# A change to a kernel

A Trainium2 kernel in raw Bass. Each change is traced through the code before it is run; then its result is given, and at the end why.

## The inputs

From the reference program:

~~~python
kernel_name = 'mk_decoder_postln_d2_seqx_r8_086ed8'
~~~

The reference program's inputs, by name, type and shape:

~~~text
x: float32 [32, 56, 128]
ctx_1024: float32 [32, 1500, 128]
L0_attn_wq: float32 [128, 128]
L0_attn_bq: float32 [128]
L0_attn_wk: float32 [128, 128]
L0_attn_bk: float32 [128]
L0_attn_wv: float32 [128, 128]
L0_attn_bv: float32 [128]
L0_attn_wo: float32 [128, 128]
L0_attn_bo: float32 [128]
L0_xattn_Wk: float32 [128, 128]
L0_xattn_Wv: float32 [128, 128]
L0_xattn_bv: float32 [128]
L0_xattn_Wq: float32 [128, 128]
L0_xattn_bq: float32 [128]
L0_xattn_Wo: float32 [128, 128]
L0_xattn_bo: float32 [128]
L0_ffn_w_up: float32 [8, 512, 128]
L0_ffn_w_down: float32 [8, 128, 512]
L0_ffn_b_up: float32 [8, 512]
L0_ffn_b_down: float32 [8, 128]
L0_ffn_w_router: float32 [8, 128]
L1_attn_ln_g: float32 [128]
L1_attn_ln_b: float32 [128]
L1_attn_mix_w: float32 [128, 1, 3]
L1_attn_mix_b: float32 [128]
L1_attn_Wi: float32 [128, 128]
L1_attn_bi: float32 [128]
L1_attn_Wsin: float32 [128, 32]
L1_attn_bsin: float32 [32]
L1_attn_Wd: float32 [128, 32]
L1_attn_bd: float32 [32]
L1_attn_Wsel: float32 [128, 32]
L1_attn_bsel: float32 [32]
L1_attn_Wso: float32 [32, 128]
L1_attn_bso: float32 [128]
L1_attn_Wg: float32 [128, 128]
L1_attn_bg: float32 [128]
L1_attn_Wout: float32 [128, 128]
L1_attn_bout: float32 [128]
L1_xattn_ln_gamma: float32 [128]
L1_xattn_ln_beta: float32 [128]
L1_xattn_w_q: float32 [128, 1024]
L1_xattn_w_kv: float32 [128, 2048]
L1_xattn_w_out: float32 [1024, 128]
L1_xattn_b_out: float32 [128]
L1_xattn_gate: float32 [1]
L1_ffn_shared_gate: float32 [256, 128]
L1_ffn_shared_up: float32 [256, 128]
L1_ffn_shared_down: float32 [128, 256]
L1_ffn_gate_w: float32 [8, 128, 256]
L1_ffn_up_w: float32 [8, 128, 256]
L1_ffn_down_w: float32 [8, 256, 128]
L1_ffn_router_w: float32 [8, 128]
L1_ffn_routing_bias: float32 [8]
~~~

## The kernel

This version passes the check below. Parts that the changes do not touch are left out, as marked.

~~~python
from contextlib import ExitStack
import numpy as np
import concourse.bass as bass
from concourse import mybir
fp32 = mybir.dt.float32
fp32r = mybir.dt.float32r
u32 = mybir.dt.uint32
fp16 = mybir.dt.float16
ALU = mybir.AluOpType
ACT = mybir.ActivationFunctionType
AX = mybir.AxisListType
B, S, D = 32, 56, 128
SP = 64
PAIRS = B // 2
# ... lines 15 to 17 left out
CT = CB * S
C, KT, KP = 1500, 12, 125
CP = KT * 128
H0, DH0, WIN = 16, 8, 32
H1, DH1 = 16, 64
E, U0, I1 = 8, 512, 256
EPS = 1e-5
NEG = -1.0e30
def this(i, n=1, per=1):
    return i * per + (per + n)
def last(i, n=1, per=1):
    return i * per + n
class Core:
    def __init__(self, nc, ctx, dram):
        self.nc, self.ctx, self.dram = nc, ctx, dram
        self.used = []
    def sb(self, ctx, name, shape, dt=fp32):
        return ctx.enter_context(self.nc.sbuf_tensor(name, shape, dt))
    def sem(self, ctx, name):
        handle = ctx.enter_context(self.nc.semaphore(name))
        self.used.append(handle.num)
        return handle
# ... lines 40 to 49 left out
def setup_phase(k):
    nc, d = k.nc, k.dram
    with ExitStack() as ctx:
# ... lines 53 to 57 left out
        psum = ctx.enter_context(nc.psum_tensor("setup_psum", [128, 8, 512], fp32))
# ... lines 59 to 61 left out
        def _(sp):
            for name, dst in k.loads:
                sp.dma_start(dst, d[name]).then_inc(k.weights_loaded, 16)
            sp.dma_start(k.x_feat[:, :, :], d["xT"]).then_inc(x_loaded, 16)
            sp.wait_ge(pads_zeroed, 1)
            for h in range(2):
                sp.dma_start(k.x_tok[h * SP:h * SP + S, :, :], d["x_pairs"][h]).then_inc(x_loaded, 16)
            sp.wait_ge(x_loaded, 3 * 16)
# ... lines 70 to 131 left out
def open_sems(engine, per, *sems):
    for s in sems:
        engine.sem_inc(s, per)
class Tail:
    def __init__(self, k, ctx, tag, inner=None, router=None, final=False, per=None):
        sem = lambda name: k.sem(ctx, f"{tag}_{name}")
# ... lines 138 to 145 left out
        self.r_ready = sem("r_ready")
# ... lines 147 to 154 left out
        self.feat_stored = sem("feat_stored")
# ... lines 156 to 167 left out
        if router is not None:
# ... lines 169 to 171 left out
            self.logits_kept = sem("logits_kept")
        self.out = self.xn2 if inner else self.xn
        self.out_ready = self.xn2_ready if inner else self.xn_ready
    def open_vector(self, dve):
        open_sems(dve, self.per, self.r_ready, self.moments_ready, self.mean_var_ready, self.xn_ready)
        if self.inner:
            open_sems(dve, self.per, self.moments2_ready, self.mean_var2_ready, self.xn2_ready)
        if self.router is not None:
            open_sems(dve, self.per, self.logits_kept)
# ... lines 181 to 188 left out
    def open_scalar(self, act):
        open_sems(act, self.per, self.feat_stored)
        if self.router is not None:
            open_sems(act, self.per, self.xnT_kept)
    def vector_moments(self, dve, i, p):
        nc = self.k.nc
        dve.wait_ge(self.r_ready, this(i, p + 1, self.per))
        nc.vector.bn_stats(self.moments[:, p, :], self.r[:, p, :]).then_inc(self.moments_ready, 1)
        dve.wait_ge(self.moments_ready, this(i, p + 1, self.per))
        dve.sem_inc(self.aggregating, 1)
# ... lines 199 to 207 left out
    def vector_normalise(self, dve, i, p):
        nc = self.k.nc
        dve.wait_ge(self.rstd_ready, this(i, p + 1, self.per))
        if self.final:
            nc.vector.tensor_scalar(self.k.x_tok[:, bass.ds(i * self.per + p, 1), :], self.r[:, p:p + 1, :],
                                    self.mean_var[:, p, 0:1], self.rstd[:, p, :], ALU.subtract, ALU.mult)\
                .then_inc(self.xn_ready, 1)
            return
        if not self.inner:
            dve.wait_ge(self.xnT_ready, last(i, p + 1, self.per))
        dve.wait_ge(self.tok_stored, last(i, p + 1, self.per))
        nc.vector.tensor_scalar(self.xn[:, p, :], self.r[:, p, :], self.mean_var[:, p, 0:1],
                                self.rstd[:, p, :], ALU.subtract, ALU.mult).then_inc(self.xn_ready, 1)
    def vector_inner_moments(self, dve, i, p):
# ... lines 222 to 225 left out
        dve.sem_inc(self.aggregating, 1)
# ... lines 227 to 241 left out
    def pool_store(self, pool, i, p):
        pool.wait_ge(self.xn_ready, this(i, p + 1, self.per))
        pool.sem_inc(self.storing, 1)
        pool.tensor_copy(self.k.x_tok[:, bass.ds(i * self.per + p, 1), :], self.xn[:, p:p + 1, :])\
            .then_inc(self.tok_stored, 1)
    def tensor_transpose(self, pe, i, p, bank):
        pe.wait_ge(self.out_ready, this(i, p + 1, self.per))
        pe.transpose(bank, self.out[:, p, :], self.k.ident[:, :]).then_inc(self.xnT_ready, 1)
    def scalar_store(self, act, i, p, bank):
        k = self.k
        act.wait_ge(self.xnT_ready, this(i, p + 1, self.per))
        if self.router is not None:
            act.wait_ge(self.logits_ready, last(i, self.per, self.per) if p == 0 else this(i, p, self.per))
            k.nc.scalar.activation(self.xnT[:, :], bank, ACT.Copy).then_inc(self.xnT_kept, 1)
        src = bank.rearrange("p (b s) -> p b s", b=2)[:, :, 0:S]
        dst = k.x_feat[:, bass.ds(2 * (i * self.per + p), 2), :]
        if self.inner:
            gain, bias = self.inner
            k.nc.scalar.activation(dst, src, ACT.Identity, bias=bias, scale=gain)\
                .then_inc(self.feat_stored, 1)
        else:
            k.nc.scalar.activation(dst, src, ACT.Copy).then_inc(self.feat_stored, 1)
    def tensor_logits(self, pe, i, p, bank):
        pe.wait_ge(self.xnT_kept, this(i, p + 1, self.per))
        pe.matmul(bank, self.xnT[:, :], self.router[:, :], start=True, stop=True).then_inc(self.logits_ready, 1)
    def vector_logits(self, dve, i, p, bank):
        dve.wait_ge(self.logits_ready, this(i, p + 1, self.per))
        self.k.nc.vector.tensor_copy(self.k.logits[:, bass.ds(i * self.per + p, 1), :],
                                     bank.unsqueeze(1)).then_inc(self.logits_kept, 1)
class PairSteps:
    PER = 2
    def __init__(self, **lag):
        self.lag = lag
        self.fill = -(-max(lag.values()) // self.PER) * self.PER
    def count(self, i, s, lag):
        pairs = s - lag + 1
        if isinstance(i, int):
            pairs = max(min(pairs, PAIRS - i * self.PER), -i * self.PER)
        return this(i, pairs, self.PER)
    def pair(self, i, s, stage):
        d = s - self.lag[stage]
        if isinstance(i, int) and not 0 <= i * self.PER + d < PAIRS:
            return None
        return i + d // self.PER, d % self.PER
    def run(self, engine, step):
        PER = self.PER
        for s in range(self.fill):
            step(s // PER, s % PER)
        with engine.Fori(self.fill // PER, PAIRS // PER) as i:
            for s in range(PER):
                step(i, s)
        for s in range(PAIRS, PAIRS + max(self.lag.values())):
            step(s // PER, s % PER)
def self_attention_phase(k):
    nc = k.nc
    HP = H0 // 2
    steps = PairSteps(project=0, scores=1, transpose=2, attend=3, output=4, norm=5)
    PER, pair, n = steps.PER, steps.pair, steps.count
    with ExitStack() as ctx:
        t = Tail(k, ctx, "sa", per=PER)
        sem = lambda name: k.sem(ctx, "sa_" + name)
# ... lines 303 to 316 left out
        psum = ctx.enter_context(nc.psum_tensor("sa_psum", [128, 8, 512], fp32))
# ... lines 318 to 320 left out
        xbo_ready, keys_ready, scores_ready = sem("xbo_ready"), sem("keys_ready"), sem("scores_ready")
        masked, max_ready, shifted = sem("masked"), sem("max_ready"), sem("shifted")
        exp_ready, sum_ready, rinv_ready = sem("exp_ready"), sem("sum_ready"), sem("rinv_ready")
        prT_ready, prT_kept = sem("prT_ready"), sem("prT_kept")
        o_ready, o_kept, oT_ready, oT_kept, y_ready = sem("o_ready"), sem("o_kept"), sem("oT_ready"), sem("oT_kept"), sem("y_ready")
        block = ctx.enter_context(nc.Block())
        @block.sync
        def _(sp):
            for name, dst in k.late_loads:
                sp.dma_start(dst, k.dram[name]).then_inc(late_weights_loaded, 16)
            for p in range(2):
                sp.dma_start(k.ctxT[:, p, :, :], k.dram["ctxT"][2 * p:2 * p + 2, :, :].rearrange("b d c -> d b c"))\
                    .then_inc(k.ctxT_loaded[p], 16)
                sp.dma_start(k.ctxN[:, p, :, :], k.dram["ctxP"][2 * p:2 * p + 2, :, :, :].rearrange("b q t d -> q b (t d)"))\
                    .then_inc(k.ctxN_loaded[p], 16)
            sp.wait_ge(late_weights_loaded, 16 * len(k.late_loads))
        @block.gpsimd
        def _(pool):
            open_sems(pool, PER, xbo_ready, keys_ready)
            t.open_pool(pool)
            def step(i, s):
# ... lines 342 to 345 left out
                if at:
                    j, p = at
                    pool.wait_ge(k_kept, this(j, p + 1, PER))
                    pool.wait_ge(scores_ready, last(j, p + 1, PER))
# ... lines 350 to 355 left out
                if at:
                    j, p = at
                    pool.wait_ge(t.r_ready, last(j, p + 1, PER))
# ... lines 359 to 365 left out
        def _(pe):
            open_sems(pe, PER, kq_ready, v_ready, scores_ready, prT_ready, o_ready, oT_ready, y_ready)
            t.open_tensor(pe)
            pe.wait_ge(qs_zeroed, 1)
            def step(i, s):
                at = pair(i, s, "project")
                if at:
                    j, p = at
                    x = k.x_feat[:, bass.ds(2 * (j * PER + p), 2), :]
# ... lines 375 to 377 left out
                at = pair(i, s, "scores")
                if at:
# ... lines 380 to 383 left out
                    for half in range(2):
                        for hh in range(2):
                            done = nc.tensor.matmul(psum[half * SP:(half + 1) * SP, hh, 0:8 * S], qs[:, p, half, :],
                                                    kexp[:, p, half, hh * 8:(hh + 1) * 8, :], start=True, stop=True)
                    done.then_inc(scores_ready, 1)
                at = pair(i, s, "output")
                if at:
                    j, p = at
                    pe.wait_ge(o_kept, this(j, p + 1, PER))
                    pe.wait_ge(t.r_ready, this(j, p, PER))
                    nc.tensor.transpose(psum[:, 7, 0:128], on[:, p, :], k.ident[:, :]).then_inc(oT_ready, 1)
                at = pair(i, s, "transpose")
                if at:
                    j, p = at
                    pe.wait_ge(exp_ready, this(j, p + 1, PER))
# ... lines 399 to 405 left out
                    for half in range(2):
                        done = nc.tensor.matmul(psum[0:2 * S, 2, half * D:(half + 1) * D],
                                                xdup[:, p, half, :, :], k.wvT0[:, :], start=True, stop=True)
                    done.then_inc(v_ready, 1)
                at = pair(i, s, "norm")
                if at:
                    pe.wait_ge(oT_kept, n(i, s, 4))
                    pe.wait_ge(t.r_ready, n(i, s, 5))
                    t.tensor_transpose(pe, *at, psum[:, 7, 256:384])
                at = pair(i, s, "output")
                if at:
                    j, p = at
                    pe.wait_ge(oT_kept, this(j, p + 1, PER))
                    pe.wait_ge(t.feat_stored, n(i, s, 5))
# ... lines 420 to 422 left out
                if at:
# ... lines 424 to 427 left out
                    for half in range(2):
                        for hp in range(HP):
                            done = nc.tensor.matmul(psum[half * SP:(half + 1) * SP, 6, hp * 16:(hp + 1) * 16],
                                                    prT[:, p, hp, half * SP:(half + 1) * SP],
                                                    vexp[:, p, half, hp * 16:(hp + 1) * 16], start=True, stop=True)
                    done.then_inc(o_ready, 1)
            steps.run(pe, step)
        @block.vector
        def _(dve):
            open_sems(dve, PER, masked, max_ready, shifted, sum_ready, rinv_ready, o_kept, v_kept)
            t.open_vector(dve)
            dve.memset(qs[:, :, :, :], 0.0).then_inc(qs_zeroed, 1)
            def step(i, s):
                at = pair(i, s, "norm")
                if at:
                    t.vector_normalise(dve, *at)
                at = pair(i, s, "scores")
                if at:
                    j, p = at
                    dve.wait_ge(scores_ready, this(j, p + 1, PER))
                    dve.wait_ge(exp_ready, last(j, p + 1, PER))
# ... lines 449 to 453 left out
                    nc.vector.reduce_max(mx[:, p, :], sm[:, p, :, :], AX.X).then_inc(max_ready, 1)
                    dve.wait_ge(max_ready, this(j, p + 1, PER))
# ... lines 456 to 459 left out
                if at:
                    j, p = at
                    dve.wait_ge(exp_ready, this(j, p + 1, PER))
                    nc.vector.reduce_sum(rs[:, p, :], pr[:, p, :, :], AX.X).then_inc(sum_ready, 1)
                    dve.wait_ge(sum_ready, this(j, p + 1, PER))
                    nc.vector.reciprocal(rinv[:, p, :], rs[:, p, :]).then_inc(rinv_ready, 1)
# ... lines 466 to 471 left out
                at = pair(i, s, "output")
                if at:
# ... lines 474 to 476 left out
                    nc.vector.tensor_tensor(t.r[:, p, :], psum[:, 7, 128:256], xbo[:, p, :], ALU.add)\
                        .then_inc(t.r_ready, 1)
                    t.vector_moments(dve, j, p)
                at = pair(i, s, "attend")
                if at:
                    j, p = at
                    dve.wait_ge(rinv_ready, this(j, p + 1, PER))
# ... lines 484 to 489 left out
            steps.run(dve, step)
        @block.scalar
        def _(act):
            open_sems(act, PER, exp_ready, prT_kept, oT_kept, k_kept, q_kept, xdup_ready)
            t.open_scalar(act)
            act.wait_ge(qs_zeroed, 1)
            def step(i, s):
                at = pair(i, s, "project")
                if at:
# ... lines 499 to 503 left out
                    act.wait_ge(scores_ready, last(j, p + 1, PER))
                    nc.scalar.activation(qs[:, p, :, 0:S], psum[:, 3, 2 * S:4 * S].rearrange("p (b s) -> p b s", b=2),
                                         ACT.Identity, bias=k.bq0_scaled[:, :], scale=DH0 ** -0.5).then_inc(q_kept, 1)
                at = pair(i, s, "output")
                if at:
# ... lines 509 to 511 left out
                    nc.scalar.activation(oT[:, p, :], psum[:, 7, 0:128], ACT.Identity, bias=k.bv0[:, :])\
                        .then_inc(oT_kept, 1)
                at = pair(i, s, "scores")
                if at:
                    j, p = at
                    act.wait_ge(v_ready, last(j, p + 1, PER))
                    nc.scalar.activation(xdup[:, p, :, :, :], k.x_feat[:, bass.ds(2 * (j * PER + p), 2), :]
                                         .unsqueeze(2).to_broadcast([128, 2, 2, S]), ACT.Copy).then_inc(xdup_ready, 1)
                at = pair(i, s, "transpose")
                if at:
# ... lines 522 to 524 left out
                    nc.scalar.activation(prT[:, p, :, :].rearrange("p (a h) s -> p a (h s)", a=2),
                                         psum[0:2 * S, 4:6, :], ACT.Copy).then_inc(prT_kept, 1)
                at = pair(i, s, "norm")
                if at:
                    t.scalar_store(act, *at, psum[:, 7, 256:384])
                at = pair(i, s, "scores")
                if at:
                    j, p = at
                    act.wait_ge(shifted, this(j, p + 1, PER))
                    act.wait_ge(prT_ready, last(j, p + 1, PER))
                    act.wait_ge(sum_ready, last(j, p + 1, PER))
                    nc.scalar.activation(pr[:, p, :, :], sm[:, p, :, :], ACT.Exp).then_inc(exp_ready, 1)
            steps.run(act, step)
# ... lines 538 to 544 stand in the diff
        sem = lambda name: k.sem(ctx, "ca_" + name)
        qp = k.sb(ctx, "ca_qp", [128, 2, S])
        qk = k.sb(ctx, "ca_qk", [128, 2, 2, SP])
        ctxT, ctxN, ctxT_loaded, ctxN_loaded = k.ctxT, k.ctxN, k.ctxT_loaded, k.ctxN_loaded
        pr = k.sb(ctx, "ca_pr", [128, 2, CP])
        prT = k.sb(ctx, "ca_prT", [128, 2, KT, 128])
        negmax = k.sb(ctx, "ca_negmax", [128, 2, 1])
        rs = k.sb(ctx, "ca_rs", [128, 2, 1])
        rinv = k.sb(ctx, "ca_rinv", [128, 2, 1])
        xb = k.sb(ctx, "ca_xb", [128, 2, D])
# ... lines 555 to 561 stand in the diff
        prT_ready, even_kept, odd_kept = sem("prT_ready"), sem("even_kept"), sem("odd_kept")
        pv_ready, o_kept, oT_ready, oT_kept, y_ready, xb_ready = (
            sem("pv_ready"), sem("o_kept"), sem("oT_ready"), sem("oT_kept"), sem("y_ready"), sem("xb_ready"))
        k.used += k.context_semaphores
        block = ctx.enter_context(nc.Block())
        @block.sync
# ... lines 568 to 574 stand in the diff
            def load_N(i, p):
                sp.wait_ge(pv_ready, last(i, p + 1, PER))
                sp.dma_start(ctxN[:, p, :, :],
                             k.dram["ctxP"][bass.ds(4 * i + 2 * p, 2), :, :, :].rearrange("b q t d -> q b (t d)"))\
                    .then_inc(ctxN_loaded[p], 16)
            for p in range(PER):
                load_T(1, p)
            with sp.Fori(1, PAIRS // PER - 1) as i:
                for p in range(PER):
                    load_T(i + 1, p)
                    load_N(i, p)
            for p in range(PER):
                load_N(PAIRS // PER - 1, p)
        @block.gpsimd
        def _(pool):
            open_sems(pool, PER, xb_ready)
            t.open_pool(pool)
            def step(i, s):
                at = pair(i, s, "norm")
                if at:
                    t.pool_store(pool, *at)
                at = pair(i, s, "values")
                if at:
                    j, p = at
                    pool.wait_ge(t.r_ready, last(j, p + 1, PER))
                    pool.tensor_tensor(xb[:, p:p + 1, :], k.x_tok[:, bass.ds(j * PER + p, 1), :],
                                       k.cross_row[:, :].unsqueeze(1), ALU.add).then_inc(xb_ready, 1)
                at = pair(i, s, "output")
                if at:
                    t.pool_rstd(pool, *at)
            steps.run(pool, step)
        @block.tensor
        def _(pe):
            open_sems(pe, PER, qp_ready, qk_ready, scores_ready, pv_ready, oT_ready, y_ready)
            open_sems(pe, 3 * PER, prT_ready)
            t.open_tensor(pe)
            pe.wait_ge(qk_zeroed, 1)
            def transposes(j, p, r):
                for c in range(4):
                    kt = 4 * r + c
                    done = nc.tensor.transpose(psum[:, 4 + r % 2, c * 128:(c + 1) * 128],
# ... lines 616 to 622 stand in the diff
                                                ctxN[:, p, half, kt * D:(kt + 1) * D],
                                                start=(kt == 0), stop=(kt == KT - 1))
                return done
            def step(i, s):
                at = pair(i, s, "project")
                if at:
# ... lines 629 to 635 stand in the diff
                if at:
                    j, p = at
                    pe.wait_ge(qk_kept, this(j, p + 1, PER))
                    pe.wait_ge(ctxT_loaded[p], (j + 1) * 16)
                    pe.wait_ge(exp_ready, this(j, p, PER))
                    for c in range(4):
                        for half in range(2):
# ... lines 643 to 648 stand in the diff
                    pe.wait_ge(o_kept, this(j, p + 1, PER))
                    pe.wait_ge(qp_kept, n(i, s, 0))
# ... lines 651 to 669 stand in the diff
                    pe.wait_ge(ctxN_loaded[p], (j + 1) * 16)
                    pe.wait_ge(even_kept, this(j, 2 * p + 2, 2 * PER))
# ... lines 672 to 677 stand in the diff
                    pe.wait_ge(qp_kept, this(j, p + 1, PER))
                    pe.wait_ge(oT_kept, n(i, s, 4))
                    pe.wait_ge(t.feat_stored, n(i, s, 5))
                    nc.tensor.matmul(psum[:, 7, 0:2 * S], k.wk0x[:, :], qp[:, :, :], start=True, stop=True)\
# ... lines 682 to 688 stand in the diff
                    pe.wait_ge(oT_kept, this(j, p + 1, PER))
                    pe.wait_ge(qk_kept, n(i, s, 0))
                    pe.wait_ge(t.feat_stored, n(i, s, 5))
                    nc.tensor.matmul(psum[:, 7, 128:256], oT[:, p, :], k.value_out0[:, :], start=True, stop=True)\
                        .then_inc(y_ready, 1)
                at = pair(i, s, "transpose")
                if at:
# ... lines 696 to 719 stand in the diff
                    dve.wait_ge(qp_ready, this(j, p + 1, PER))
# ... lines 721 to 732 stand in the diff
                    dve.wait_ge(prT_ready, this(j, 3 * p + 1, 3 * PER))
# ... lines 734 to 739 stand in the diff
                    dve.wait_ge(y_ready, this(j, p + 1, PER))
                    dve.wait_ge(xb_ready, this(j, p + 1, PER))
                    nc.vector.scalar_tensor_tensor(t.r[:, p, :], psum[:, 7, 128:256], rinv[:, p, :], xb[:, p, :],
                                                   ALU.mult, ALU.add).then_inc(t.r_ready, 1)
                    t.vector_moments(dve, j, p)
                at = pair(i, s, "transpose")
                if at:
                    j, p = at
# ... lines 748 to 770 stand in the diff
        def _(act):
            open_sems(act, PER, exp_ready, odd_kept, o_kept, qk_kept, oT_kept)
            t.open_scalar(act)
            act.wait_ge(qk_zeroed, 1)
            def step(i, s):
                at = pair(i, s, "output")
                if at:
                    j, p = at
                    act.wait_ge(oT_ready, this(j, p + 1, PER))
                    act.wait_ge(y_ready, last(j, p + 1, PER))
                    nc.scalar.activation(oT[:, p, :], psum[:, 7, 0:128], ACT.Copy).then_inc(oT_kept, 1)
                at = pair(i, s, "transpose")
                if at:
                    j, p = at
                    act.wait_ge(prT_ready, this(j, 3 * p + 2, 3 * PER))
                    act.wait_ge(pv_ready, last(j, p + 1, PER))
                    nc.scalar.activation(prT[:, p, 4:8, :].rearrange("p a b -> p (a b)"), psum[:, 5, :],
                                         ACT.Copy).then_inc(odd_kept, 1)
# ... lines 789 to 794 stand in the diff
                    act.wait_ge(max_ready, this(j, p + 1, PER))
                    act.wait_ge(prT_ready, last(j, 3 * p + 3, 3 * PER))
# ... lines 797 to 809 stand in the diff
                    act.wait_ge(pv_ready, this(j, p + 1, PER))
                    act.wait_ge(oT_ready, last(j, p + 1, PER))
                    nc.scalar.activation(o_tok[:, p, :], psum[:, 6, 0:128], ACT.Copy).then_inc(o_kept, 1)
            steps.run(act, step)
def routing_phase(k, layer):
    nc = k.nc
    with ExitStack() as ctx:
        sem = lambda name: k.sem(ctx, f"route{layer}_{name}")
        sb = lambda name, shape, dt=fp32: k.sb(ctx, f"route{layer}_{name}", shape, dt)
        best = sb("best", [128, PAIRS, 8])
        index_u = sb("index_u", [128, PAIRS, 8], u32)
        index = sb("index", [128, PAIRS, 2])
        gap, e2, total, inv, w2 = (sb(x, [128, PAIRS, 1]) for x in ("gap", "e2", "total", "inv", "w2"))
        hot = sb("hot", [128, PAIRS, E])
        first = sb("first", [128, PAIRS, E])
        biased = sb("biased", [128, PAIRS, E])
        step_done, exp_ready, biased_ready, gap_ready = sem("step_done"), sem("exp_ready"), sem("biased_ready"), sem("gap_ready")
        fold_loaded = [sem("query_key_loaded"), sem("value_out_loaded")]
        fold_ready, fold_kept = sem("fold_ready"), sem("fold_kept")
        psum = ctx.enter_context(nc.psum_tensor(f"route{layer}_psum", [128, 8, 512], fp32))
# ... lines 830 to 844 left out
        def _(sp):
            if layer == 0:
                for x, (name, dst) in enumerate(fold_loads):
                    sp.dma_start(dst[:, :, :], k.dram[name]).then_inc(fold_loaded[x // 2], 16)
                return
            for name, loads in k.expert_loads.items():
                for array, dst in loads:
                    sp.dma_start(dst, k.dram[array]).then_inc(loaded[name], 16)
        wide = lambda v: v.to_broadcast([128, PAIRS, E])
        experts = k.expert_index[:, :].unsqueeze(1).to_broadcast([128, PAIRS, E])
# ... lines 855 to 868 left out
        def _(dve):
# ... lines 870 to 875 left out
            values = k.logits
            if layer == 1:
                nc.vector.tensor_tensor(biased[:, :, :], k.logits[:, :, :],
                                        k.router_bias_row1[:, :].unsqueeze(1).to_broadcast([128, PAIRS, E]),
                                        ALU.add).then_inc(biased_ready, 1)
                dve.wait_ge(exp_ready, 1)
                values = first
            for g in range(PAIRS):
                last_max = nc.vector.max(best[:, g, :], values[:, g, :])
            step(last_max)
            for g in range(PAIRS):
                last_index = nc.vector.max_index(index_u[:, g, :], best[:, g, :], values[:, g, :])
            step(last_index)
            step(nc.vector.tensor_copy(index[:, :, :], index_u[:, :, 0:2]))
            if layer == 0:
                nc.vector.tensor_tensor(gap[:, :, :], best[:, :, 1:2], best[:, :, 0:1], ALU.subtract).then_inc(gap_ready, 1)
                dve.wait_ge(exp_ready, 1)
# ... lines 893 to 927 left out
        def _(act):
            if layer == 1:
                act.wait_ge(biased_ready, 1)
                nc.scalar.activation(first[:, :, :], biased[:, :, :], ACT.Sigmoid).then_inc(exp_ready, 1)
            else:
                act.wait_ge(gap_ready, 1)
                nc.scalar.activation(e2[:, :, :], gap[:, :, :], ACT.Exp).then_inc(exp_ready, 1)
            for name, (source, high, low) in k.parts.items():
                split_ready(act, name)
                for e in range(NE):
                    nc.scalar.activation(high[:, e], source[:, e], ACT.Copy).then_inc(high_kept[name], 1)
            for g in range(FOLDS):
# ... lines 940 to 942 left out
                nc.scalar.activation(dst[:, h:h + 4, :], psum[:, g, :].rearrange("p (h n) -> p h n", h=4), ACT.Copy)\
                    .then_inc(fold_kept, 1)
def expert_phase(k, layer):
# ... lines 946 to 949 left out
    with ExitStack() as ctx:
# ... lines 951 to 954 left out
        sem = lambda name: k.sem(ctx, f"{tag}_{name}")
        sb = lambda name, shape, dt=fp32: k.sb(ctx, f"{tag}_{name}", shape, dt)
# ... lines 957 to 963 left out
        part = sb("part", [128, 2, CT])
        acc = sb("acc", [128, CB, S])
        mixed = sb("mixed", [128, CB, SP])
        psum = ctx.enter_context(nc.psum_tensor(f"{tag}_psum", [128, 8, 512], fp32))
# ... lines 968 to 992 left out
        def _(pool):
# ... lines 994 to 998 left out
            def chunk(i, tail, first=False, end=False):
                pool.wait_ge(spread_ready, last(i, E, E))
                pool.tensor_copy(wc[:, :, :], k.expert_weights[:, bass.ds(i * CK, CK), :]).then_inc(wc_ready, 1)
# ... lines 1002 to 1027 left out
        def _(sp):
            if not final:
                return
            with sp.Fori(0, CHUNKS) as i:
                sp.wait_ge(t.xn_ready, n(i, CK - 1))
                for h in range(2):
                    sp.dma_start(k.out[bass.ds(i * CB, CB), :, :].rearrange("(g h) s d -> h s g d", h=2)[h],
                                 k.x_tok[h * SP:h * SP + S, bass.ds(i * CK, CK), :]).then_inc(out_stored, 16)
            sp.wait_ge(out_stored, CHUNKS * 2 * 16)
        @block.tensor
        def _(pe):
# ... lines 1039 to 1048 left out
            def chunk(i, tail, first=False, end=False):
                x = (x_hi[:, :], x_lo[:, :])
                def spread_weights(e):
                    if e >= 2:
                        pe.wait_ge(spread_kept, this(i, e - 1, E))
                    if not first:
                        if 0 <= e - 3 < CK:
                            pe.wait_ge(t.r_ready, last(i, e - 2, CK))
# ... lines 1057 to 1072 left out
                def project(e):
                    pe.wait_ge(part_ready, slot(i, e))
                    if not first and not final and 0 <= e - 3:
                        pe.wait_ge(t.feat_stored, last(i, min(e - 2, CK), CK))
# ... lines 1077 to 1085 left out
                if not first:
                    pe.wait_ge(t.r_ready, last(i, 0, CK))
# ... lines 1088 to 1097 left out
            def tail(i, e, at, after=False):
                if at == 0 and 0 <= e - 1 < CK:
                    if e == 1:
                        pe.wait_ge(acc_ready, this(i, NE - 1, NE - 1))
                    if after:
                        pe.wait_ge(spread_kept, this(i, E, E))
                        if e >= 3:
                            pe.wait_ge(t.r_ready, this(i, e - 2, CK))
# ... lines 1106 to 1109 left out
                if at == 2 and 0 <= e - 3 < CK and not final:
                    if after:
                        pe.wait_ge(part_ready, this(i, NE, NE))
                        if e >= 5:
                            pe.wait_ge(t.feat_stored, this(i, e - 4, CK))
# ... lines 1115 to 1119 left out
        def _(dve):
# ... lines 1121 to 1140 left out
            def chunk(i, tail, first=False, end=False):
# ... lines 1142 to 1163 left out
                def weigh(e):
# ... lines 1165 to 1183 left out
                    elif e < E:
                        dve.wait_ge(spread_kept, this(i, e + 1, E))
                        nc.vector.tensor_tensor(part[:, e % 2, :], src, spread[:, e % 3, :], ALU.mult).then_inc(part_ready, 1)
                    else:
                        nc.vector.tensor_copy(part[:, e % 2, :], src).then_inc(part_ready, 1)
# ... lines 1189 to 1204 left out
            def tail(i, e, at, after=False):
                p = e - 1
                if at == 1 and 0 <= p < CK:
                    dve.wait_ge(y_ready, n(i, p))
                    nc.vector.tensor_tensor(t.r[:, p:p + 1, :], psum[:, 6 + e % 2, 0:128].unsqueeze(1),
                                            k.x_tok[:, bass.ds(i * CK + p, 1), :], ALU.add).then_inc(t.r_ready, 1)
# ... lines 1211 to 1223 left out
        def _(act):
# ... lines 1225 to 1229 left out
            def x_high(i):
                act.wait_ge(up_ready, last(i, NT, NT) if layer == 0 else last(i, 2 * NT, 2 * NT))
                nc.scalar.activation(x_hi[:, :].rearrange("p (b s) -> p b s", b=CB), k.x_feat[:, bass.ds(i * CB, CB), :],
                                     ACT.Copy).then_inc(x_hi_ready, 1)
            x_high(0)
            def chunk(i, tail, first=False, end=False):
                def high(u):
# ... lines 1237 to 1240 left out
                    nc.scalar.activation(hid_hi[:, e % 2, j, :], hid[:, u % HR, :], ACT.Copy).then_inc(hi_ready, 1)
# ... lines 1242 to 1277 left out
def state_space_phase(k):
    nc = k.nc
    N1 = 32
    with ExitStack() as ctx:
        sem = lambda name: k.sem(ctx, "ss_" + name)
        sb = lambda name, shape: k.sb(ctx, "ss_" + name, shape)
# ... lines 1284 to 1293 left out
        psum = ctx.enter_context(nc.psum_tensor("ss_psum", [128, 8, 512], fp32))
        zeroed, h_ready, xb_ready, xb2_ready = sem("zeroed"), sem("h_ready"), sem("xb_ready"), sem("xb2_ready")
        step_done, proj_ready, act_ready = sem("step_done"), sem("proj_ready"), sem("act_ready")
        state_out_ready, out_ready, r_ready = sem("state_out_ready"), sem("out_ready"), sem("r_ready")
# ... lines 1298 to 1300 left out
        xT_ready, feat_stored, tok_stored = sem("xT_ready"), sem("feat_stored"), sem("tok_stored")
# ... lines 1302 to 1469 left out
def cross_attention_phase(k):
    nc = k.nc
    W = C // 3
# ... lines 1473 to 1482 left out
    NR = 3
# ... lines 1484 to 1494 left out
    with ExitStack() as ctx:
        t = Tail(k, ctx, "xa", router=k.router1, per=1)
        sem = lambda name: k.sem(ctx, "xa_" + name)
        sb = lambda name, shape, dt=fp32: k.sb(ctx, "xa_" + name, shape, dt)
        q_full = sb("q_full", [128, 2, S, H1])
        q_hi, q_lo = sb("q_hi", [128, 2, S, H1], fp32r), sb("q_lo", [128, 2, S, H1], fp32r)
        ctxT, ctxP = sb("ctxT", [128, C]), sb("ctxP", [128, CP])
# ... lines 1502 to 1506 left out
        negmax, rs, rinv = sb("negmax", [128, 2, 1]), sb("rs", [128, 2, 1]), sb("rinv", [128, 2, 1])
# ... lines 1508 to 1511 left out
        psum = ctx.enter_context(nc.psum_tensor("xa_psum", [128, 8, 512], fp32))
        ctxT_loaded, ctxP_loaded = sem("ctxT_loaded"), sem("ctxP_loaded")
        top_spread, top_ready, unit_ready, scale_ready = sem("top_spread"), sem("top_ready"), sem("unit_ready"), sem("scale_ready")
        q_ready, q_kept, q_hi_ready, q_lo_ready = sem("q_ready"), sem("q_kept"), sem("q_hi_ready"), sem("q_lo_ready")
        c_hi_ready, c_lo_ready, splitting = sem("c_hi_ready"), sem("c_lo_ready"), sem("splitting")
        issuing = sem("issuing")
        n_scaled, n_hi_ready, n_lo_ready = sem("n_scaled"), sem("n_hi_ready"), sem("n_lo_ready")
        scores_ready, max_ready, exp_ready = sem("scores_ready"), sem("max_ready"), sem("exp_ready")
        total_ready, rinv_ready = sem("total_ready"), sem("rinv_ready")
# ... lines 1521 to 1525 left out
        pv_ready, on_kept = sem("pv_ready"), sem("on_kept")
# ... lines 1527 to 1668 left out
        def _(pe):
# ... lines 1670 to 1675 left out
            def project(i, c):
# ... lines 1677 to 1680 left out
            def scores(i, s):
# ... lines 1682 to 1695 left out
            def values(i, g, part):
                units, b = GROUP_UNITS[g], g // 2
                m = len(units)
                if part == 0:
                    pe.wait_ge(n_lo_ready, this(i, b + 1, 2))
                    pe.wait_ge(on_kept, this(i, g, NG))
                    for s in units:
                        if s not in TURNED:
                            pe.wait_ge(transposed[s], (i + 1) * 16)
                for s in units:
                    if s in TURNED:
                        pe.wait_ge(turn_kept[s], this(i, part + 1, NR))
                out = psum[:, 6, 0:128 * m].rearrange("p (a b) -> p a b", a=m)
                s0 = P_SLOT[units[0]]
                for kt in range(part * KT // m, (part + 1) * KT // m):
                    nh, nl = (v[:, b, kt * 128:(kt + 1) * 128] for v in (n_hi, n_lo))
                    ph, pl = (prT[:, s0:s0 + m, x * KT + kt, :] for x in range(2))
                    nc.tensor.matmul(out, nh, ph, start=(kt == 0), stop=False)
                    nc.tensor.matmul(out, nh, pl, start=False, stop=False)
                    done = nc.tensor.matmul(out, nl, ph, start=False, stop=(kt == KT - 1))
                if part == m - 1:
                    done.then_inc(pv_ready, 1)
            def turn(i, u, r, first=False, end=False):
# ... lines 1719 to 1732 left out
                for j in range(KT // NR):
                    for x in range(2):
                        kt = r * (KT // NR) + j
# ... lines 1736 to 1793 left out
        def _(dve):
# ... lines 1795 to 1798 left out
            def maximum(i, s):
                bank = 3 * (s % 2)
                top = (bank + 1) * 512 + W
# ... lines 1802 to 1941 left out
    sb = lambda name, shape, dt=fp32: k.sb(ctx, name, shape, dt)
# ... lines 1943 to 1954 left out
    sb = lambda name, shape, dt=fp32: k.sb(ctx, name, shape, dt)
# ... lines 1956 to 1977 left out
    k.logits = sb("logits", [128, PAIRS, E])
# ... lines 1979 to 1981 left out
    sem = lambda name: k.sem(ctx, name)
# ... lines 1983 to 2000 left out
    sb = lambda name, shape: k.sb(ctx, name, shape)
# ... lines 2002 to 2007 left out
def declare_context_ring(k, ctx):
    k.ctxT = k.sb(ctx, "ctxT", [128, 2, 2, C])
    k.ctxN = k.sb(ctx, "ctxN", [128, 2, 2, KT * D])
    k.ctxT_loaded = [ctx.enter_context(k.nc.semaphore(f"ctxT_loaded{p}")) for p in range(2)]
    k.ctxN_loaded = [ctx.enter_context(k.nc.semaphore(f"ctxN_loaded{p}")) for p in range(2)]
# ... lines 2013 to 2019 left out
    sb = lambda name, shape: k.sb(ctx, name, shape)
# ... lines 2021 to 2032 left out
    ctx = a["ctx_1024"]
# ... lines 2034 to 2106 left out
~~~

## The check

Each version is built for the chip and then run in the instruction-level simulator with its race detector on. The run must end, and the outputs must be finite and agree with the reference within bounds. A version can fail by a data race, a semaphore race, a deadlock, NaN or inf, wrong values, a read of memory that it has not written, or a refusal by the build. The simulator fills memory that was never written with NaN and refuses most reads of bytes that still belong to an earlier tile. The race detector takes semaphore waits and drains, with what follows from them, as order. Queue order serves between TensorE's matmuls and transposes, except in the row-tile case below; on another engine it does not order a compute instruction's write after an earlier compute instruction's read, whatever the distance. It also counts as data races, when nothing orders them, two engines on one PSUM bank and 32-partition quadrant, reads included; two matmuls from different row tiles of one tiling mode into one bank and quadrant; and two Pool instructions in which different Q7 cores both read or both write the same 16 partitions, the cores being counted from each operand's start partition. A wait on an engine's compute instruction covers its earlier compute instructions. Most reads of SBUF or PSUM bytes last written under another tensor's name are refused, padding included.

## Change 1, to the kernel above

~~~diff
--- before.py
+++ after.py
@@ -538,7 +538,7 @@
 def context_attention_phase(k):
     nc = k.nc
     Q4 = C // 4
-    steps = PairSteps(project=0, scores=1, transpose=2, values=3, output=4, norm=5)
+    steps = PairSteps(project=0, scores=1, transpose=2, values=3, output=4, norm=5, logits=6)
     PER, pair, n = steps.PER, steps.pair, steps.count
     with ExitStack() as ctx:
         t = Tail(k, ctx, "ca", router=k.router0, per=PER)
@@ -555,7 +555,8 @@
         o_tok = k.sb(ctx, "ca_o_tok", [128, 2, 128])
         oT = k.sb(ctx, "ca_oT", [128, 2, 128])
         psum = ctx.enter_context(nc.psum_tensor("ca_psum", [128, 8, 512], fp32))
-        tops = k.sb(ctx, "ca_tops", [128, PAIRS])
+        tops = k.sb(ctx, "ca_tops", [128, 2 * PAIRS])
+        issuing = sem("issuing")
         top_ready, ctx_max_ready = sem("top_ready"), sem("ctx_max_ready")
         qk_zeroed, qp_ready, qp_kept, qk_ready, qk_kept = sem("qk_zeroed"), sem("qp_ready"), sem("qp_kept"), sem("qk_ready"), sem("qk_kept")
         scores_ready, max_ready, exp_ready, rinv_ready = sem("scores_ready"), sem("max_ready"), sem("exp_ready"), sem("rinv_ready")
@@ -568,7 +569,9 @@
         def _(sp):
             def load_T(i, p):
                 sp.wait_ge(scores_ready, last(i, p + 1, PER))
-                sp.wait_ge(top_ready, last(i, p + 1, PER))
+                sp.sem_inc(issuing, 1)
+                sp.wait_ge(top_ready, last(i, 2 * p + 2, 2 * PER))
+                sp.sem_inc(issuing, 1)
                 sp.dma_start(ctxT[:, p, :, :],
                              k.dram["ctxT"][bass.ds(4 * i + 2 * p, 2), :, :].rearrange("b d c -> d b c"))\
                     .then_inc(ctxT_loaded[p], 16)
@@ -616,7 +619,7 @@
                                                pr[:, p, kt * 128:(kt + 1) * 128], k.ident[:, :])
                 done.then_inc(prT_ready, 1)
             def values(p, part):
-                for kt in range(part * KT // 2, (part + 1) * KT // 2):
+                for kt in range(part * KT // 3, (part + 1) * KT // 3):
                     for half in range(2):
                         done = nc.tensor.matmul(psum[half * SP:(half + 1) * SP, 6, 0:D],
                                                 prT[:, p, kt, half * SP:(half + 1) * SP],
@@ -629,7 +632,6 @@
                     j, p = at
                     pe.wait_ge(qk_kept, n(i, s, 1))
                     pe.wait_ge(t.r_ready, n(i, s, 5))
-                    pe.wait_ge(t.logits_kept, n(i, s, 6))
                     nc.tensor.matmul(psum[:, 7, 0:2 * S], k.wqT0x[:, :], k.x_feat[:, bass.ds(2 * (j * PER + p), 2), :],
                                      start=True, stop=True).then_inc(qp_ready, 1)
                 at = pair(i, s, "scores")
@@ -643,6 +645,20 @@
                             done = nc.tensor.matmul(psum[half * SP:(half + 1) * SP, c, 0:Q4], qk[:, p, half, :],
                                                     ctxT[:, p, half, c * Q4:(c + 1) * Q4], start=True, stop=True)
                     done.then_inc(scores_ready, 1)
+                at = pair(i, s, "logits")
+                if at:
+                    pe.wait_ge(qp_kept, n(i, s, 0))
+                    pe.wait_ge(t.r_ready, n(i, s, 5))
+                    pe.wait_ge(t.feat_stored, n(i, s, 6))
+                    t.tensor_logits(pe, *at, psum[:, 7, 384:384 + E])
+                at = pair(i, s, "transpose")
+                if at:
+                    j, p = at
+                    pe.wait_ge(exp_ready, this(j, p + 1, PER))
+                    pe.wait_ge(even_kept, this(j, 2 * p, 2 * PER))
+                    transposes(j, p, 0)
+                    pe.wait_ge(odd_kept, this(j, p, PER))
+                    transposes(j, p, 1)
                 at = pair(i, s, "output")
                 if at:
                     j, p = at
@@ -651,19 +667,6 @@
                     pe.wait_ge(t.logits_kept, n(i, s, 6))
                     nc.tensor.transpose(psum[:, 7, 0:128], o_tok[:, p, :], k.ident[:, :])\
                         .then_inc(oT_ready, 1)
-                at = pair(i, s, "transpose")
-                if at:
-                    j, p = at
-                    pe.wait_ge(exp_ready, this(j, p + 1, PER))
-                    pe.wait_ge(even_kept, this(j, 2 * p, 2 * PER))
-                    transposes(j, p, 0)
-                    pe.wait_ge(odd_kept, this(j, p, PER))
-                    transposes(j, p, 1)
-                at = pair(i, s, "norm")
-                if at:
-                    pe.wait_ge(qp_kept, n(i, s, 0))
-                    pe.wait_ge(oT_kept, n(i, s, 4))
-                    t.tensor_transpose(pe, *at, psum[:, 7, 256:384])
                 at = pair(i, s, "values")
                 if at:
                     j, p = at
@@ -672,6 +675,14 @@
                     pe.wait_ge(odd_kept, this(j, p + 1, PER))
                     pe.wait_ge(o_kept, this(j, p, PER))
                     values(p, 0)
+                at = pair(i, s, "norm")
+                if at:
+                    pe.wait_ge(t.logits_kept, n(i, s, 6))
+                    pe.wait_ge(oT_kept, n(i, s, 4))
+                    t.tensor_transpose(pe, *at, psum[:, 7, 256:384])
+                at = pair(i, s, "values")
+                if at:
+                    values(at[1], 1)
                 at = pair(i, s, "project")
                 if at:
                     j, p = at
@@ -682,7 +693,7 @@
                         .then_inc(qk_ready, 1)
                 at = pair(i, s, "values")
                 if at:
-                    values(at[1], 1).then_inc(pv_ready, 1)
+                    values(at[1], 2).then_inc(pv_ready, 1)
                 at = pair(i, s, "output")
                 if at:
                     j, p = at
@@ -696,24 +707,23 @@
                     j, p = at
                     pe.wait_ge(even_kept, this(j, 2 * p + 1, 2 * PER))
                     transposes(j, p, 2)
-                at = pair(i, s, "norm")
-                if at:
-                    pe.wait_ge(t.feat_stored, n(i, s, 5))
-                    pe.wait_ge(t.r_ready, n(i, s, 4))
-                    pe.wait_ge(qk_kept, n(i, s, 0))
-                    t.tensor_logits(pe, *at, psum[:, 7, 384:384 + E])
             steps.run(pe, step)
         @block.vector
         def _(dve):
-            open_sems(dve, PER, max_ready, rinv_ready, qp_kept, top_ready)
-            open_sems(dve, 2 * PER, even_kept)
+            open_sems(dve, PER, max_ready, rinv_ready, qp_kept)
+            open_sems(dve, 2 * PER, even_kept, top_ready)
             t.open_vector(dve)
             dve.memset(pr[:, :, C:CP], 0.0)
             dve.memset(qk[:, :, :, :], 0.0).then_inc(qk_zeroed, 1)
+            def top(i, s, half):
+                at = pair(i, s, "scores")
+                if at:
+                    j, p = at
+                    if half == 0:
+                        dve.wait_ge(ctxT_loaded[p], (j + 1) * 16)
+                    nc.vector.tensor_reduce(tops[:, bass.ds(j * 2 * PER + 2 * p + half, 1)], ctxT[:, p, half, :], AX.X,
+                                            ALU.max, apply_absolute_value=True).then_inc(top_ready, 1)
             def step(i, s):
-                at = pair(i, s, "norm")
-                if at:
-                    t.vector_normalise(dve, *at)
                 at = pair(i, s, "project")
                 if at:
                     j, p = at
@@ -721,12 +731,12 @@
                     dve.wait_ge(qk_ready, this(j, p, PER))
                     nc.vector.tensor_scalar(qp[:, :, :].rearrange("p b s -> p (b s)"), psum[:, 7, 0:2 * S], k.bq0x[:, :],
                                             D ** -0.5, ALU.add, ALU.mult).then_inc(qp_kept, 1)
-                at = pair(i, s, "scores")
-                if at:
-                    j, p = at
-                    dve.wait_ge(scores_ready, this(j, p + 1, PER))
-                    nc.vector.tensor_reduce(negmax[:, p, :], psum[:, 0:4, 0:Q4], AX.XY, ALU.max, negate=True)\
-                        .then_inc(max_ready, 1)
+                at = pair(i, s, "norm")
+                if at:
+                    t.vector_normalise(dve, *at)
+                at = pair(i, s, "logits")
+                if at:
+                    t.vector_logits(dve, *at, psum[:, 7, 384:384 + E])
                 at = pair(i, s, "transpose")
                 if at:
                     j, p = at
@@ -734,6 +744,13 @@
                     dve.wait_ge(pv_ready, last(j, p + 1, PER))
                     nc.vector.tensor_copy(prT[:, p, 0:4, :].rearrange("p a b -> p (a b)"), psum[:, 4, :])\
                         .then_inc(even_kept, 1)
+                at = pair(i, s, "scores")
+                if at:
+                    j, p = at
+                    dve.wait_ge(scores_ready, this(j, p + 1, PER))
+                    nc.vector.tensor_reduce(negmax[:, p, :], psum[:, 0:4, 0:Q4], AX.XY, ALU.max, negate=True)\
+                        .then_inc(max_ready, 1)
+                top(i, s, 0)
                 at = pair(i, s, "output")
                 if at:
                     j, p = at
@@ -748,23 +765,12 @@
                     dve.wait_ge(t.r_ready, last(j, p + 1, PER))
                     dve.wait_ge(exp_ready, this(j, p + 1, PER))
                     nc.vector.reciprocal(rinv[:, p, :], rs[:, p, :]).then_inc(rinv_ready, 1)
-                at = pair(i, s, "norm")
-                if at:
-                    t.vector_logits(dve, *at, psum[:, 7, 384:384 + E])
-                at = pair(i, s, "transpose")
-                if at:
-                    j, p = at
                     dve.wait_ge(prT_ready, this(j, 3 * p + 3, 3 * PER))
                     nc.vector.tensor_copy(prT[:, p, 8:12, :].rearrange("p a b -> p (a b)"), psum[:, 4, :])\
                         .then_inc(even_kept, 1)
-                at = pair(i, s, "scores")
-                if at:
-                    j, p = at
-                    dve.wait_ge(ctxT_loaded[p], (j + 1) * 16)
-                    nc.vector.tensor_reduce(tops[:, bass.ds(j * PER + p, 1)], ctxT[:, p, :, :], AX.XY, ALU.max,
-                                            apply_absolute_value=True).then_inc(top_ready, 1)
+                top(i, s, 1)
             steps.run(dve, step)
-            dve.wait_ge(top_ready, last(PAIRS // PER, PER, PER))
+            dve.wait_ge(top_ready, last(PAIRS // PER, 2 * PER, 2 * PER))
             nc.vector.tensor_reduce(k.ctx_max[:, :], tops[:, :], AX.X, ALU.max).then_inc(ctx_max_ready, 1)
             dve.wait_ge(ctx_max_ready, 1)
         @block.scalar
@@ -789,6 +795,13 @@
                 at = pair(i, s, "norm")
                 if at:
                     t.scalar_store(act, *at, psum[:, 7, 256:384])
+                at = pair(i, s, "project")
+                if at:
+                    j, p = at
+                    act.wait_ge(qk_ready, this(j, p + 1, PER))
+                    act.wait_ge(scores_ready, last(j, p + 1, PER))
+                    nc.scalar.activation(qk[:, p, :, 0:S], psum[:, 7, 0:2 * S].rearrange("p (b s) -> p b s", b=2),
+                                         ACT.Copy).then_inc(qk_kept, 1)
                 at = pair(i, s, "scores")
                 if at:
                     j, p = at
@@ -797,13 +810,6 @@
                     act.wait_ge(rinv_ready, last(j, p + 1, PER))
                     nc.scalar.activation(pr[:, p, 0:C].rearrange("p (a c) -> p a c", a=4), psum[:, 0:4, 0:Q4],
                                          ACT.Exp, bias=negmax[:, p, :], accum_out=rs[:, p, :]).then_inc(exp_ready, 1)
-                at = pair(i, s, "project")
-                if at:
-                    j, p = at
-                    act.wait_ge(qk_ready, this(j, p + 1, PER))
-                    act.wait_ge(scores_ready, last(j, p + 1, PER))
-                    nc.scalar.activation(qk[:, p, :, 0:S], psum[:, 7, 0:2 * S].rearrange("p (b s) -> p b s", b=2),
-                                         ACT.Copy).then_inc(qk_kept, 1)
                 at = pair(i, s, "values")
                 if at:
                     j, p = at
~~~

### Trace

1. The hunks in order:
   - `logits=6` joins the lags.
   - `tops` doubles to [128, 32], and the semaphore `issuing` is new.
   - `load_T` waits on `top_ready` in units of four per iteration.
   - `values` splits 12 key tiles into thirds (bank 6).
   - The qp matmul loses its `logits_kept` wait.
   - PE logits (bank 7, columns 384:392) moves after scores.
   - PE transposes 0 and 1 move before output, and norm moves between value parts.
   - Value part 2 now signals `pv_ready`, and the old logits block goes.
   - DVE opens `top_ready` at 4 and splits the context maximum in two. Normalise, negmax, logits and the second even copy are reordered.
   - The final DVE wait uses 2 * PER.
   - ACT does the qk copy before the exponential.

2. Step counts. `fill` = ceil(6/2)*2 = 6, the loop runs i = 3..7 (steps 6..15), and the tail runs steps 16..21. Logits of pair s-6 runs at steps 6..21, so all 16 pairs are covered. In the loop at s=1, d = -5 gives i-3, slot 1, which is right. At step 4 `n(i, s, 6)` clamps to the opening value 2. The count closes.

3. Who keeps bank 7 exclusive? PE order in one step is qp, logits, oT (0:128), xnT (256:384), qk, y (128:256). DVE reads qp, logits and y; ACT reads oT, xnT and qk. The Trainium skill makes any two engines on one bank and quadrant a collision, so each write needs every earlier reader finished.
   - qp(s): `qk_kept, n(i, s, 1)` and `t.r_ready, n(i, s, 5)` cover qk and y of s-1. xnT(s-1) was covered at qk(s-1) or y(s-1) by `feat_stored, n(i, s, 5)`. Logits of s-1 was covered by `t.logits_kept, n(i, s, 6)` before xnT(s-1). qp(s) therefore needs no `logits_kept` wait of its own.
   - logits(s): `qp_kept, n(i, s, 0)`, `r_ready` n 5 and `feat_stored` n 6. At step 16 no qp runs, so does qk(15) stay unguarded? y at step 15 waited `qk_kept, n(i, s, 0)` = all 16. Closed.
   - oT(s): `qp_kept` and `logits_kept, n(i, s, 6)`, which now includes this step's logits.
   - xnT(s): `logits_kept` and `oT_kept, n(i, s, 4)`. Its lost `qp_kept` wait is met by logits from step 6 on, and by oT at step 5.
   - qk(s) waits `oT_kept` and `feat_stored` n 5; y(s) adds `qk_kept` n 0.
   - Tail: step 20 has logits(14), then xnT(15). Step 21 has logits(15) after `feat_stored` reaches its 16th pair. DVE and ACT never read the bank together, since each read is confirmed before the next producer.

4. Single buffer `xnT` in SBUF. ACT overwrites it for pair s-5 after `logits_ready` counts pair s-6. PE issues that logits earlier in the same step, before the transpose for s-5. For p = 0, `last(i, per, per)` is 2i+2, equal to `this(i, 0)`. PE's read waits `xnT_kept, this(i, p + 1)`. No overlap and no circular wait appear.

5. Deadlock, step s.
   - PE qp and scores need only step s-1 results and loads. DVE qp frees PE logits, then DVE normalise (rstd from Pool at s-1) and logits run.
   - PE transposes 0 and 1 need exp and copies from s-1. DVE's first even copy follows, then negmax, whose scores came earlier on PE.
   - PE oT needs `logits_kept`, which DVE gives before the even copy. ACT copies oT, copies odd tiles, then stores xnT; PE xnT sits after oT and transpose 1.
   - PE qk needs `feat_stored`, and ACT qk then gives `qk_kept` to y. ACT exp comes after qk and needs negmax, which DVE issues before waiting for y.
   - DVE's r needs y and Pool's xb; the final even copy needs transposes 2, whose gate `even_kept, this(j, 2p+1, 2*PER)` was met earlier. All edges run forward.

6. `top_ready`. Opened at 4, it gains two per pair. `load_T(1, 0)` waits 4+2 = 6 and `load_T(1, 1)` waits 8: pairs 0 and 1 done. `load_T(2, 0)` waits 10, pair 2 done. The last is 8*4+4 = 36 = 4 + 32 increments. Only DVE increments it, in order. Columns `j * 2 * PER + 2 * p + half` run 0..31, so all of `tops` is written before its reduction. Half 1 has no load wait of its own, but half 0 on the same engine waited `(j + 1) * 16`, and SP reloads only after both. `issuing` has no waiter on it, so no wait can be met wrongly.

7. SP cycle. `load_T(2, 0)` needs top 1 at the end of DVE step 3. That needs PE transposes 2 at step 3, hence values of pair 0, already loaded. `load_N(1, 0)` then serves values at step 5. A middle trip, `load_T(i+1, 1)`, needs step 2i+2, ahead of `load_N(i, 1)` for step 2i+4. No stall.

8. Values in thirds: kt 0..3, 4..7, 8..11. Start is at kt 0 and stop at kt 11; both remain once per half, and the halves occupy different quadrants. Interleaved xnT and qk go to bank 7, so their flag clearing does not reach bank 6. All three prT thirds are confirmed before part 0 by `even_kept` 2p+2 and `odd_kept`. Part 2 signals the end; the next part 0 waits `o_kept`.

9. Banks 4, 5 and 0..3. Transposes 0 wait `even_kept, this(j, 2p, 2*PER)`, so bank 4 of the prior pair is read; transposes 1 wait `odd_kept`. Scores wait `exp_ready` of the prior pair, and exp waits `max_ready`, so negmax and exp do not coincide.

10. Same-engine reuse on DVE, where queue order is not enough. `negmax[p]`: ACT's read two pairs back reaches DVE through `exp_ready` to scores to `scores_ready`, still before the moved reduction. `t.r[p]`: normalise of pair s-6 read it; y(s) follows xnT(s), which waited `xn_ready`, so `y_ready` orders the overwrite. `rinv[p]`: `r_ready, last` precedes the reciprocal. `prT` third 2 follows the `pv_ready` wait in the first copy. On ACT, qk still waits `scores_ready, last`, and pr still waits `prT_ready, last`.

11. Operands: `tops` slices are [128, 1] from [128, 1500] over X, an ordinary VectorE reduction in SBUF. SBUF growth is 64 bytes per partition, with one more semaphore; the total of semaphores is in unprinted lines.

12. Weighing: no fault was found. The riskiest new access is PE logits in bank 7 ahead of oT and xnT, closed by its `feat_stored, n(i, s, 6)` wait and by `logits_kept, n(i, s, 6)` before the writes that follow. The forecast is a pass, with residual doubt over unprinted Tail lines.

Verdict before the run: it passes the check (chance of passing: 89 in 100).

### Result

The version passed the check. It also gave the right result on a Trainium2 chip.

## Why change 1 passed

A near version failed with a data race:

~~~text
PsumBankConflict: PSUM bank conflict (core 0): PE WRITE(ca_psum) and the earlier Activation READ(ca_psum) both use PSUM bank 7, partitions 0-31, and nothing orders them: the earlier instruction is Activation instruction #225 and engine PE is only synchronized with Activation instructions through #224.
Prior Instruction I-3008 : ACT Activation out=[dt.float32@x_feat_set+1680:[[1792, 128], [1, 112]]] in=[dt.float32@ca_psum_set+3840:[[4096, 128], [64, 2], [1, 56]], 0, 1, 0] func=ActivationFunctionType.Copy  update:S[ca_feat_stored]++1
[cut]
~~~

From that version to this one:

~~~diff
--- before.py
+++ after.py
@@ -650,4 +650,5 @@
                     pe.wait_ge(qp_kept, n(i, s, 0))
                     pe.wait_ge(t.r_ready, n(i, s, 5))
+                    pe.wait_ge(t.feat_stored, n(i, s, 6))
                     t.tensor_logits(pe, *at, psum[:, 7, 384:384 + E])
                 at = pair(i, s, "transpose")
~~~

The easiest place to break is PE's last bank-7 write, logits of pair 15 at step 21. `scalar_store` reads the transposed bank twice: a Copy that raises `xnT_kept`, then the read that raises `feat_stored`. `tensor_logits` waits only for `xnT_kept`, so the second read may still be running.

On earlier steps another wait covers it. Logits at step s follow the store of pair s-6, made at step s-1. PE's qk (to step 15) or y (to step 19) then waited `pe.wait_ge(t.feat_stored, n(i, s, 5))` at step s-1. Step 20 has neither qk nor y, so pair 15 needs the added `pe.wait_ge(t.feat_stored, n(i, s, 6))`. At step 21 it asks for 18: the opening 2 plus 16.

The near version lacks that line. Its message fits: the read is `ca_psum_set+3840`, bank 7 column 256, and `x_feat_set+1680` is 15 × 112, pair 15. PE had reached Activation #224, likely the `xnT_kept` Copy; #225 raises `ca_feat_stored`. The PE writer is not named, but is likely logits of pair 15. The rule is the check's, and the PSUM skill page's: two engines on one bank and quadrant must be ordered. The version before the change had `feat_stored` n 5 ahead of its logits in the norm block.

The trace in hindsight. Step 3 decided it, with "Step 21 has logits(15) after `feat_stored` reaches its 16th pair", and step 12 names that wait. Step 3 does not spell out that `xnT_kept` comes before the second bank read, nor that step 20 has no qk or y, which is why the line is needed only at the end. Recounted: `top_ready` 6, 8, 10 and 36, the clamp to 2 at step 4, and 64 bytes of growth all hold. The pass settles, for the simulator, step 11's doubt over the semaphore total and step 12's over the unprinted Tail lines; the chip result is separately stated as right.

To carry over. When a PSUM writer is moved to a later pipeline step, check that its own waits cover the last read of the bank by the other engine, and run the drain steps where the stages whose waits covered it no longer run.
